# A change to a kernel

A Trainium2 kernel in raw Bass. Each change is traced through the code before it is run; then its result is given, and at the end why.

## The inputs

From the reference program:

~~~python
kernel_name = 'mk_adj_resnorm_d2_adj_r2_a6f018'
~~~

The reference program's inputs, by name, type and shape:

~~~text
x: float32 [16, 512, 128]
adj: float32 [512, 512]
L0_gnn_alpha_train: float32 [512]
L0_gnn_w: float32 [128, 128]
L0_gnn_d: float32 [128]
L0_gnn_fc_in_w: float32 [128, 128]
L0_gnn_fc_in_b: float32 [128]
L1_gnn_W1: float32 [256, 128]
L1_gnn_b1: float32 [256]
L1_gnn_g1: float32 [256]
L1_gnn_be1: float32 [256]
L1_gnn_W2: float32 [128, 256]
L1_gnn_b2: float32 [128]
L1_gnn_g2: float32 [128]
L1_gnn_be2: float32 [128]
~~~

## The kernel

This version passes the check below. Parts that the changes do not touch are left out, as marked.

~~~python
from contextlib import ExitStack
from math import comb
import concourse.bass as bass
from concourse import mybir
F32 = mybir.dt.float32
F16 = mybir.dt.float16
BF16 = mybir.dt.bfloat16
ALU = mybir.AluOpType
ACT = mybir.ActivationFunctionType
AX_X = mybir.AxisListType.X
EULER_STEPS = 8
DT = 1.0 / EULER_STEPS
EPS = 1e-5
X_SCALE = 2.0 ** 6
L_SCALE = 2.0 ** 10
C_SCALE = 2.0 ** 8
W_SCALE = 2.0 ** 8
G_SCALE = 2.0 ** 4
def resnorm_kernel(nc, x, adj, alpha, w, d, fc_w, fc_b, W1, b1, g1, be1, W2, b2, g2, be2, out):
    B, N, D = x.shape
    H = W1.shape[0]
    P = 128
    T = N // P
    HT = H // P
    GB = 4
    G = B // GB
    K3 = 3
    COEFS = EULER_STEPS + 1
    CW = D + 1
    NB = 8
    assert D == P and GB * P == N == 512 and K3 * K3 == COEFS and T == 4
    PLAN = ([("rows1", 7), ("m1_0", 1), ("wt", 0)] + [(f"m1_{t}", 1 + t) for t in range(1, T)] + [("r", 7), ("pow0", 2), ("pow1", 3)]
            + list(zip([f"m2_{t}" for t in range(T)], (0, 5, 6, 1)))
# ... lines 34 to 36 left out
               ("m3_0", 0), ("m3_1", 2), ("m3_2", 5), ("m3_3", 4), ("dinv", 6)]
            + list(zip([f"bias_{t}" for t in range(T)], (7, 3, 1, 5))))
    U = {name: n for n, (name, _) in enumerate(PLAN)}
    BANK = dict(PLAN)
    FORMER = {name: max([m for m in range(n) if PLAN[m][1] == b], default=None) for n, (name, b) in enumerate(PLAN)}
    Y_PLAN = [("p1a", 2), ("p4a", 0), ("p1b", 5), ("p4b", 7), ("p2a", 4), ("p2b", 3), ("p6a", 1), ("p7a", 6),
              ("p5a", 2), ("p6b", 5), ("p7b", 4), ("p3a", 3), ("p5b", 1), ("p3b", 6)]
    Y_READS = [("c11a", 2), ("c11b", 2), ("u2a", 1), ("u3a", 1), ("c21a", 1), ("c22a", 1), ("u2b", 1), ("u3b", 1),
               ("c21b", 1), ("c12a", 1), ("c22b", 1), ("c12b", 1)]
    Y_SPLIT = ["c11a", "c11b", "c21a", "c22a", "c21b", "c12a", "c22b", "c12b"]
    Y_LOW = {name: n + 1 - len(Y_SPLIT) for n, name in enumerate(Y_SPLIT)}
    BLOCKS = {"11": (0, 0), "12": (0, 1), "21": (1, 0), "22": (1, 1)}
    S2_ORDER = ("11", "12", "22", "21")
    S_BANK = {"c": {"11": 2, "12": 3, "22": 1, "21": 6}, "d": {"21": 0, "12": 2, "11": 5, "22": 3}}
    P_PLAN = {"c": [("p1c", 0), ("p2c", 2), ("p6c", 5), ("p7c", 4), ("p4c", 6), ("p5c", 7), ("p3c", 3)],
              "d": [("p1d", 4), ("p2d", 5), ("p6d", 6), ("p7d", 7), ("p4d", 0), ("p5d", 1), ("p3d", 2)]}
    G_PLAN = (Y_PLAN + list(zip([f"s2_{q}" for q in S2_ORDER], (0, 5, 4, 7))) + [("ec", 1)] + P_PLAN["c"]
              + P_PLAN["d"] + [("ed", 3)] + [(f"agg{b}", 4 + b) for b in range(GB)]
              + [(f"z{n}", n) for n in range(GB * HT)])
    G_READS = (Y_READS + [(f"s2_{q}", 1) for q in S2_ORDER]
               + [("p1c", 1), ("c11c", 1), ("u2c", 1), ("u3c", 1), ("c21c", 1), ("vc", 1), ("c22c", 1), ("c12c", 1)]
               + [("p1d", 1), ("c11d", 1), ("u2d", 1), ("u3d", 1), ("c21d", 1), ("vd", 1), ("c12d", 1), ("c22d", 1)]
               + [(f"agg{b}", 1) for b in range(GB)] + [(f"z{n}", 1) for n in range(GB * HT)])
    G_BANK = dict(G_PLAN)
    G_NTH = {name: n + 1 for n, (name, _) in enumerate(G_PLAN)}
    G_READ = {name: sum(k for _, k in G_READS[:n + 1]) for n, (name, _) in enumerate(G_READS)}
    PER = len(G_PLAN)
    HALF = NB // 2
    V_S = len(Y_PLAN)
    SETUP = len(PLAN) - V_S
    assert sum(k for _, k in Y_READS) == V_S and sum(k for _, k in G_READS) == PER
    LAST_IN = {k: max(n for n, (_, b) in enumerate(PLAN) if b == k) for k in range(NB)}
    S_FREED = {0: "c21a", 2: "c22a", 5: "u2b", 4: "u3b", 7: "c21b", 3: "c12a", 1: "c22b", 6: "c12b"}
    H_FREED = {0: "p1c", 2: "c11c", 5: "u2c", 4: "u3c", 6: "c21c", 7: "c22c", 1: "vc", 3: "c12c"}
    T_SCALE = 4.0
    CONSTS = 6
    STRIP = 32
    STACK = K3 * STRIP
    U_OUT = SETUP + G * PER
    U_FIN = U_OUT + B
    PAIRS = B // 2
    PLACES = NB // 2
    assert PAIRS == 2 * PLACES
    EARLY = B - GB
    TILES = B
    Z_SCALE = W_SCALE * X_SCALE
    ctx = ExitStack()
    with ctx:
        def sb(name, shape, dt=F32):
            return ctx.enter_context(nc.sbuf_tensor(name, shape, dt))
        def sem(name):
            return ctx.enter_context(nc.semaphore(name))
        banks = ctx.enter_context(nc.psum_tensor("banks", [P, NB, 512], F32))
        def room(name, cols=512):
            return banks[:, BANK[name], 0:cols]
        z_all = sb("z_all", [P, HT, B * N])
        x1_all = sb("x1_all", [P, G, 2, 2, GB, 2, D], F16)
        x1_kept = [nc.dram_tensor(f"x1_kept{g}", [P, 2 * T * GB * D], F16, kind="Internal").ap() for g in range(G)]
# ... lines 95 to 100 left out
        s2_x1 = sb("s2_x1", [P, 2, 2, GB, 2, D], F16)
# ... lines 102 to 128 left out
        agg = feats[:, 2]
# ... lines 130 to 133 left out
        QUARTER = GB * N
        def quarter(h, q):
            return z_all[:, h, q * QUARTER:(q + 1) * QUARTER]
        used = [0, 0, 0, 0]
        def place_view(n, cols):
            a = used[n]
            used[n] += cols
            assert used[n] <= QUARTER
            return quarter(*((0, 0), (1, 0), (1, 2), (0, 3))[n])[:, a:a + cols]
        def setup_view(cols):
            return place_view(next(n for n in range(3) if used[n] + cols <= QUARTER), cols)
        def early_view(cols):
            return place_view(3, cols)
# ... lines 147 to 191 left out
        h_block = {q: s01[:, 0, n] for n, q in enumerate(BLOCKS)}
        t_block = {q: s01[:, 1, n] for n, q in enumerate(BLOCKS)}
        def split_block(q, h):
            i, j = BLOCKS[q]
            return s2_flat.rearrange("p (h i j c) -> p h i j c", h=2, i=2, j=2)[:, h, i, j]
        def tile_rows(tile):
            return tile.rearrange("p (b c) -> p b c", b=2)
        def both_batches(rows):
            return rows.unsqueeze(1).broadcast_to((P, 2, 2 * D))
        def bias_block(i, k):
            return both_batches(bias[:, k, 2 * i:2 * i + 2, :].rearrange("p t d -> p (t d)"))
        def l3_block(i, j):
            return l3_sum[:, 2 * j:2 * j + 2, i * (N // 2):(i + 1) * (N // 2)]
        L3_PLACE = {3: l3_block(0, 0), 1: l3_block(1, 0), 2: l3_block(1, 1), 4: l3_block(0, 1)}
        B_SUMS = ((2, "22"), (3, "12"), (4, "21"), (1, "11"))
        B_PLACE = dict(B_SUMS)
        B_SPLIT = ("11", "21", "22")
        def x_block(i, j):
            return x_raw[:, 2 * j:2 * j + 2, 2 * i:2 * i + 2, :]
        def m_block(p, i):
            k, j = {1: (0, 0), 3: (0, 1), 2: (1, 1), 4: (1, 0)}[i]
            return m_sum[p][:, 2 * k:2 * k + 2, j * (N // 2):(j + 1) * (N // 2)]
        X_SUMS = ((1, x_block(1, 1)), (3, x_block(1, 0)), (2, x_block(0, 0)), (4, x_block(0, 1)))
        X_PLACE = dict(X_SUMS)
        X_NTH = {i: n + 1 for n, (i, _) in enumerate(X_SUMS)}
        X_ORDER = (2, 3, 1, 4)
        def halves(tile):
            return tile.rearrange("p (b n) -> p b n", b=2)
        def y_block(name, h):
            i, j, p = int(name[1]) - 1, int(name[2]) - 1, "ab".index(name[3])
            return feats[:, 1 + p, 2 * i:2 * i + 2, h, j * (N // 2):(j + 1) * (N // 2)]
# ... lines 223 to 235 left out
        bank_read = sem("bank_read")
# ... lines 237 to 285 left out
        x1_ready = sem("x1_ready")
        x1_hi = sem("x1_hi")
# ... lines 288 to 316 left out
        def _(sp):
# ... lines 318 to 330 left out
            def transpose_x():
                sp.dma_start(x_feats.rearrange("p h t b n -> p (h t b) n"),
                             x_nodes[:, :, :, :, :].rearrange("p h t b d -> p (h t b d)"),
                             transpose=True).then_inc(x_transposed, 16)
            def save_x1(g):
                sp.wait_ge(x1_lo, g * T + T)
                sp.dma_start(x1_kept[g], s2_flat).then_inc(x1_saved, 16)
# ... lines 338 to 348 left out
            sp.wait_ge(x1_saved, 16 * G)
            for g in range(G):
                sp.dma_start(x1_flat[:, g], x1_kept[g]).then_inc(x1_loaded, 16)
            for pair in range(PAIRS - 1):
                sp.wait_ge(fin_act, pair + 1)
                g, t = divmod(pair * 2, T)
                for j in range(2):
                    sp.dma_start(out_tiled[g, t + j], y_fin[:, pair % PLACES, j]).then_inc(stored[pair % PLACES], 16)
            sp.wait_ge(fin_act, PAIRS)
            sp.dma_start(out_tiled[G - 1, T - 2], y_fin[:, PLACES - 1, 0]).then_inc(last_stored, 16)
            sp.wait_ge(last_rows_ready, 1)
            sp.dma_start(out_tiled[G - 1, T - 1][:, GB // 2:GB], y_fin[:, PLACES - 1, 1, GB // 2:GB]).then_inc(last_stored, 16)
            for q in range(PLACES):
                sp.wait_ge(stored[q], 32 * (PAIRS // PLACES) - (32 if q == PLACES - 1 else 0))
            sp.wait_ge(last_stored, 16 * 3)
        LN_ORDER = ("11", "21", "12", "22")
        L3_ORDER = (2, 3, 4, 1)
        ROWS = 2 * GB
        FIN_STEPS = [(p, (0, ROWS)) for p in range(PAIRS - 2)] + [
            (PAIRS - 2, (0, GB)), (PAIRS - 2, (GB, ROWS)), (PAIRS - 1, (0, GB)), (PAIRS - 1, (GB, GB + 2)),
            (PAIRS - 1, (GB + 2, ROWS))]
        LATE_PAIRS = PAIRS - 2
        EPS_OUT = EPS * (G_SCALE * X_SCALE) ** 2
        FIN_DONE = {p: max(n for n, step in enumerate(FIN_STEPS) if step[0] == p) + 1 for p in range(PAIRS)}
        def out_place(n, b):
            k = HALF if n == TILES - 1 and b >= GB // 2 else (HALF + n) % NB
            return banks[:, k, b * D:(b + 1) * D]
        def out_banks(p):
            a = (HALF + 2 * p) % NB
            return banks[:, a:a + 2, :].rearrange("p b n -> p (b n)")
        act_order = ([f"m1_{t}" for t in range(T)] + [f"m2_{t}" for t in range(T)]
                     + [f"m2_whole_{t}" for t in range(T)] + [f"y1_{b}" for b in range(GB)] + [f"at_{t}" for t in range(T)] + ["w12"] + [f"y2_{b}" for b in range(GB)]
                     + [f"c{i}" for i in range(K3)] + ["u", "g"] + [f"m3_{t}" for t in range(T)])
        act_nth = {name: n + 1 for n, name in enumerate(act_order)}
        Y_ACT = ["p1a", "p1b"] + Y_SPLIT
        act_nth_v = {v: n + 1 for n, v in enumerate(
            Y_ACT + [f"agg{b}" for b in range(GB)] + [f"z{n}" for n in range(GB * HT)])}
        ACT_PER = len(act_nth_v)
        ACT_SETUP = len(act_order) - len(Y_ACT)
# ... lines 388 to 398 left out
            def block_sums(p):
                b11, b12, b21, b22 = (m_block(p, i) for i in (1, 3, 4, 2))
                pool.tensor_tensor(b11, b12, b11, ALU.subtract).then_inc(m_summed, 1)
                pool.wait_ge(m_summed, p * 4 + 1)
                pool.tensor_tensor(b12, b22, b12, ALU.subtract).then_inc(m_summed, 1)
                pool.wait_ge(m_summed, p * 4 + 2)
                pool.tensor_tensor(b22, b22, b11, ALU.subtract).then_inc(m_summed, 1)
                pool.wait_ge(m_summed, p * 4 + 3)
                pool.tensor_tensor(b21, b21, b22, ALU.subtract).then_inc(m_summed, 1)
# ... lines 408 to 415 left out
            def layernorm_columns(t, n):
                pool.wait_ge(ln_var, n + 1)
                pool.tensor_tensor(rstd[:, t, 0:GB], var[:, t, 0:GB], half[:, 0:GB], ALU.pow).then_inc(ln_rstd, 1)
                pool.wait_ge(ln_rstd, n + 1)
                pool.tensor_tensor(shift[:, t, 0:GB], neg_mean[:, t, 0:GB], rstd[:, t, 0:GB],
                                   ALU.mult).then_inc(ln_shift, 1)
            def x1_low(n, q, nth):
                pool.wait_ge(x1_hi, nth + 1)
                pool.tensor_tensor(split_block(q, 1), h_block[q], split_block(q, 0),
                                   ALU.subtract).then_inc(x1_lo, 1)
# ... lines 426 to 440 left out
            def block_low(blocks, q, nth):
                pool.wait_ge(b_hi, nth)
                pool.tensor_tensor(split_block(q, 1), blocks[q], split_block(q, 0), ALU.subtract).then_inc(b_lo, 1)
            def x_sums(g):
                a11, a12, a21, a22 = (X_PLACE[i] for i in (2, 4, 3, 1))
                pool.wait_ge(x_lo, g + 1)
                pool.tensor_tensor(a22, a21, a22, ALU.add).then_inc(x_summed, 1)
                pool.wait_ge(x_summed, g * 4 - 3)
                pool.tensor_tensor(a21, a11, a21, ALU.subtract).then_inc(x_summed, 1)
                pool.wait_ge(x_summed, g * 4 - 2)
                pool.tensor_tensor(a11, a22, a11, ALU.subtract).then_inc(x_summed, 1)
                pool.wait_ge(x_summed, g * 4 - 1)
                pool.tensor_tensor(a12, a12, a11, ALU.subtract).then_inc(x_summed, 1)
            def y_low(name, g):
                pool.wait_ge(act_read, g * ACT_PER + (ACT_SETUP + act_nth_v[name]))
                pool.tensor_tensor(y_block(name, 1), halves(y_sum[name]), y_block(name, 0),
                                   ALU.subtract).then_inc(y_lo, 1)
# ... lines 458 to 498 left out
        X_HALVES = (slice(0, T // 2), slice(T // 2, T))
        def carry_act(n):
            nc.scalar.activation(scratch[:, n:n + 1], half[:, 0:1], ACT.Copy)
        def carry_dve(n):
            nc.vector.memset(scratch[:, n:n + 1], 0.0)
        @block.scalar
        def _(act):
# ... lines 506 to 512 left out
            def x_high():
                for ts in X_HALVES:
                    act.activation(x_nodes[:, 0, ts], x_raw[:, ts], ACT.Copy, scale=X_SCALE).then_inc(x_hi, 1)
            def take(name, dst, scale=1.0, cols=512):
                act.wait_ge(matmuls_done, U[name] + 1)
                act.activation(dst, room(name, cols), ACT.Copy, scale=scale).then_inc(act_read, 1)
# ... lines 519 to 536 left out
            def block_sums_high(p):
                act.wait_ge(m_summed, p * 4 + 4)
                for i in range(1, 5):
                    act.activation(m_win[p][:, i - 1, 0], m_block(p, i), ACT.Copy).then_inc(m_win_hi, 1)
# ... lines 541 to 567 left out
            def group(g, first, last):
                u0 = g * PER + SETUP
                def hi_of(v, dst, scale):
                    act.wait_ge(matmuls_done, u0 + G_NTH[v])
                    act.activation(dst, banks[:, G_BANK[v], :], ACT.Copy, scale=scale).then_inc(act_read, 1)
                def x_win_high(n):
                    i = X_ORDER[n]
                    act.wait_ge(x_summed, g * 4 + (X_NTH[i] - 4))
                    act.activation(x_win[:, 0, i - 1], X_PLACE[i], ACT.Copy, scale=X_SCALE).then_inc(x_win_hi, 1)
                def p1_out(y):
                    act.wait_ge(matmuls_done, u0 + G_NTH["p1" + y])
                    act.activation(y_p1[y], banks[:, G_BANK["p1" + y], :], ACT.Copy,
                                   scale=1.0 / L_SCALE).then_inc(act_read, 1)
                def y_high(name):
                    act.wait_ge(bank_read, u0 + G_READ[name])
                    act.activation(y_block(name, 0), halves(y_sum[name]), ACT.Copy).then_inc(act_read, 1)
                if not first:
# ... lines 585 to 592 left out
                def block_high(blocks, q, ready):
                    act.wait_ge(bank_read, u0 + G_READ[ready])
                    act.activation(split_block(q, 0), blocks[q], ACT.Copy).then_inc(b_hi, 1)
                def b_win_high(places, i, nth):
                    act.wait_ge(b_summed, g * 8 + nth)
                    act.activation(b_win_flat[:, i - 1, 0], places[B_PLACE[i]], ACT.Copy).then_inc(b_win_hi, 1)
                block_high(h_block, "11", "s2_11")
                b_win_high(t_block, 2, 2)
                b_win_high(t_block, 3, 3)
                block_high(h_block, "21", "s2_21")
                b_win_high(t_block, 4, 4)
                b_win_high(t_block, 1, 1)
                block_high(h_block, "22", "s2_22")
                if first:
                    for i in L3_ORDER:
# ... lines 608 to 610 left out
                        act.wait_ge(ahat_f32, t + 1)
                        act.activation(ahat[:, 0, t, :], at_sb[:, t, :], ACT.Copy).then_inc(ahat_hi, 1)
                block_high(t_block, "11", "c11c")
                block_high(t_block, "21", "c21c")
                for i, nth in ((2, 6), (3, 7), (4, 8), (1, 5)):
                    b_win_high(h_block, i, nth)
                block_high(t_block, "22", "c12c")
                for n, q in enumerate(LN_ORDER):
                    act.wait_ge(ln_shift, g * T + (n + 1))
                    for r in range(GB):
                        row = h_block[q][:, r * D:(r + 1) * D]
                        ins = act.activation(row, row, ACT.Identity, scale=rstd[:, n, r:r + 1],
                                             bias=shift[:, n, r:r + 1])
                    ins.then_inc(x1_ready, 1)
                    act.wait_ge(x1_ready, g * T + (n + 1))
                    act.activation(split_block(q, 0), h_block[q], ACT.Copy).then_inc(x1_hi, 1)
                for b in range(GB):
                    if b == 2 and not last:
                        act.wait_ge(x_loaded, g * (16 * GB) + 32 * GB)
                        x_high()
                    hi_of(f"agg{b}", agg[:, b, 0, :], 1.0 / L_SCALE)
                for b in range(GB):
                    for h in range(HT):
                        z = f"z{b * HT + h}"
                        act.wait_ge(bank_read if last else matmuls_done, u0 + (G_READ if last else G_NTH)[z])
                        act.activation(z_all[:, h, bass.ds(g * (GB * N) + b * N, N)], banks[:, G_BANK[z], :],
                                       ACT.Copy).then_inc(act_read, 1)
                act.wait_ge(x1_saved, g * 16 + 16)
                carry_act(2)
            group(0, True, False)
            with act.Fori(1, G - 1) as g:
                group(g, False, False)
            group(G - 1, False, True)
            def relu(p, h, a, e):
                return act.activation(y_full[:, p % 2, h, a:e], z_all[:, h, p * 2 * N + a:p * 2 * N + e], ACT.Relu,
                                      scale=bnw[:, 4, h:h + 1], bias=bnw[:, 5, h:h + 1])
            def hidden(p):
                if p >= 2:
                    act.wait_ge(matmuls_done, U_OUT + 2 * (p - 2) + 2)
                for h in range(HT):
                    relu(p, h, 0, 2 * N).then_inc(y_full_ready, 2)
            def out_high(p):
                act.wait_ge(bank_read, U_OUT + 2 * p + 2)
                act.activation(o_split[:, p, 0, :], out_banks(p), ACT.Copy, scale=X_SCALE / Z_SCALE).then_inc(o_hi, 1)
# ... lines 655 to 667 left out
            def normalise(p, n):
                j, b = n // GB, n % GB
                return act.activation(y_fin[:, p % PLACES, j, b], out_place(2 * p + j, b), ACT.Copy,
                                      scale=rstd[:, p % PLACES, n:n + 1])
# ... lines 672 to 690 left out
        def _(dve):
            steps = [0]
            def step(ins):
                steps[0] += 1
                ins.then_inc(dve_step, 1)
                dve.wait_ge(dve_step, steps[0])
# ... lines 697 to 721 left out
            def lo_of(name, dst, scale=1.0, cols=512):
                dve.wait_ge(act_read, act_nth[name])
                dve.scalar_tensor_tensor(dst[1], room(name, cols), scale, dst[0], ALU.mult,
                                         ALU.subtract).then_inc(bank_read, 1)
# ... lines 726 to 772 left out
            def x_low(g):
                for n, ts in enumerate(X_HALVES):
                    dve.wait_ge(x_hi, g * 2 + (n + 1))
                    last = dve.scalar_tensor_tensor(x_nodes[:, 1, ts].rearrange("p t b d -> p (t b d)"),
                                                    x_raw[:, ts].rearrange("p t b d -> p (t b d)"), X_SCALE,
                                                    x_nodes[:, 0, ts].rearrange("p t b d -> p (t b d)"),
                                                    ALU.mult, ALU.subtract)
                last.then_inc(x_lo, 1)
            def power(t, p):
                lo_of(f"m{p + 1}_{t}", (m_pow[:, p, 0, t, :], m_pow[:, p, 1, t, :]), 1.0 / L_SCALE)
            def r_powers(n):
                dve.wait_ge(matmuls_done, U[f"pow{n}"] + 1)
                dve.tensor_copy(r_pow[:, (1 << n) * D:(2 << n) * D],
                                room(f"pow{n}", (1 << n) * D)).then_inc(bank_read, 1)
            def force(i):
                for j in range(EULER_STEPS - i):
                    last = dve.scalar_tensor_tensor(forced[:, j, 0:D], r_pow[:, (i - 1) * D:i * D], DT * comb(i + j, j),
                                                    forced[:, j, 0:D], ALU.mult, ALU.add)
                step(last)
            def y_low(name, i, b):
                lo_of(name, (feats[:, i, b, 0, :], feats[:, i, b, 1, :]), 1.0 / L_SCALE)
# ... lines 794 to 861 left out
            def bn_constants():
                for n, (gain, shift) in enumerate(((bn_in[:, 1, :], bn_in[:, 2, :]), (bn_in2[:, 1:2], bn_in2[:, 2:3]))):
                    for k, (v, scale) in enumerate(((gain, (X_SCALE, G_SCALE * Z_SCALE)[n]), (gain, X_SCALE * Z_SCALE), (shift, X_SCALE))):
                        last = dve.tensor_scalar(bn_const[:, n, k, 0:v.shape[1]], v, scale, None, ALU.mult)
                step(last)
            dve.wait_ge(m_win_lo, 4)
            def early_aggregate(parts, place):
                k = len(parts)
                for h, part in enumerate(parts):
                    last = dve.bn_aggr(bnmv[:, h, :], part[:, 0:EARLY].rearrange("p b s -> p (b s)"))
                step(last)
                dve.memset(place[..., 3:4], float(EARLY * N))
                dve.tensor_copy(place[..., 4:5], bnmv[:, 0:k, 0:1])
                step(dve.tensor_scalar(place[..., 5:6], bnmv[:, 0:k, 1:2], float(EARLY * N), None, ALU.mult))
            def aggregate(n, part):
                return dve.bn_aggr(bnmv[:, n, :], part.rearrange("p b s -> p (b s)")[:, EARLY * 6 - 3:B * 6])
            def group(g, first, last):
                u0 = g * PER + SETUP
                a0 = g * ACT_PER + ACT_SETUP
                if last:
                    dve.wait_ge(bank_read, u0)
                    early_aggregate([stats1[:, h] for h in range(HT)], stats1[:, :, EARLY - 1])
                def low(v, hi, lo, scale):
                    dve.wait_ge(act_read, a0 + act_nth_v[v])
                    dve.scalar_tensor_tensor(lo, banks[:, G_BANK[v], :], scale, hi, ALU.mult,
                                             ALU.subtract).then_inc(bank_read, 1)
                def x_win_low(n):
                    i = X_ORDER[n]
                    dve.wait_ge(x_win_hi, g * 4 + (n - 3))
                    dve.scalar_tensor_tensor(x_win[:, 1, i - 1], X_PLACE[i], X_SCALE, x_win[:, 0, i - 1], ALU.mult,
                                             ALU.subtract).then_inc(x_win_lo, 1)
                def add_product(dst, product, term, scale=1.0 / L_SCALE):
                    dve.wait_ge(matmuls_done, u0 + G_NTH[product])
                    return dve.scalar_tensor_tensor(dst, banks[:, G_BANK[product], :], scale, term, ALU.mult, ALU.add)
                def c11(y):
                    dve.wait_ge(act_read, a0 + act_nth_v["p1" + y])
                    add_product(y_sum["c11" + y], "p2" + y, y_p1[y]).then_inc(bank_read, 2)
                def u2(y):
                    add_product(y_u2[y], "p6" + y, y_p1[y]).then_inc(bank_read, 1)
                def u3(y):
                    dve.wait_ge(bank_read, u0 + G_READ["u2" + y])
                    add_product(y_u3[y], "p7" + y, y_u2[y]).then_inc(bank_read, 1)
                def c21(y):
                    dve.wait_ge(bank_read, u0 + G_READ["u3" + y])
                    add_product(y_sum["c21" + y], "p4" + y, y_u3[y]).then_inc(bank_read, 1)
                def u4_c22(p, y):
                    add_product(y_u2[y], "p5" + y, y_u2[y]).then_inc(u4_ready, 1)
                    add_product(y_sum["c22" + y], "p5" + y, y_u3[y]).then_inc(bank_read, 1)
                def c12(p, y):
                    dve.wait_ge(u4_ready, g * 2 + (p - 1))
                    add_product(y_sum["c12" + y], "p3" + y, y_u2[y]).then_inc(bank_read, 1)
                if not first:
                    for n in range(4):
# ... lines 915 to 927 left out
                def add_bias(dst, product, i, k, scale):
                    dve.wait_ge(matmuls_done, u0 + G_NTH[product])
                    return dve.scalar_tensor_tensor(tile_rows(dst), tile_rows(banks[:, G_BANK[product], :]), scale,
                                                    bias_block(i, k), ALU.mult, ALU.add)
                def b_sum(places, blocks, i, nth):
                    b, a = {1: (blocks["12"], blocks["11"]), 2: (blocks["22"], places["11"]),
                            3: (blocks["22"], blocks["12"]), 4: (blocks["21"], places["22"])}[i]
                    if i in (2, 4):
                        dve.wait_ge(b_summed, g * 8 + (nth - (1 if i == 2 else 2)))
                    dve.tensor_tensor(places[B_PLACE[i]], b, a, ALU.subtract).then_inc(b_summed, 1)
                def b_win_low(places, k):
                    for n, (i, q) in enumerate(B_SUMS):
                        dve.wait_ge(b_win_hi, g * 8 + (4 * k + n + 1))
                        dve.tensor_tensor(b_win_flat[:, i - 1, 1], places[q], b_win_flat[:, i - 1, 0],
                                          ALU.subtract).then_inc(b_win_lo, 1)
                def s2_out(q):
                    add_bias(h_block[q], "s2_" + q, BLOCKS[q][0], 2, 1.0 / (T_SCALE * C_SCALE)).then_inc(bank_read, 1)
                def read(name):
                    dve.wait_ge(bank_read, u0 + G_READ[name])
                def first_sums(blocks, y, k, scale):
                    dve.wait_ge(b_win_lo, g * 8 + (6 - 4 * k))
                    add_bias(blocks["12"], "p1" + y, 0, k, scale).then_inc(bank_read, 1)
                    read("p1" + y)
                    dve.wait_ge(b_win_lo, g * 8 + (8 - 4 * k))
                    add_product(blocks["11"], "p2" + y, blocks["12"], scale).then_inc(bank_read, 1)
                def u2_sum(blocks, y, scale):
                    add_product(blocks["12"], "p6" + y, blocks["12"], scale).then_inc(bank_read, 1)
                def u3_sum(blocks, y, k, scale):
                    read("u2" + y)
                    dve.tensor_tensor(tile_rows(blocks["22"]), tile_rows(blocks["12"]),
                                      both_batches(bias_step[:, k].rearrange("p t d -> p (t d)")),
                                      ALU.add).then_inc(u2_stepped, 1)
                    dve.wait_ge(u2_stepped, g * 2 + (2 - k))
                    add_product(blocks["22"], "p7" + y, blocks["22"], scale).then_inc(bank_read, 1)
                def c21_sum(blocks, y, scale):
                    read("u3" + y)
                    add_product(blocks["21"], "p4" + y, blocks["22"], scale).then_inc(bank_read, 1)
                def u4_sum(blocks, y, scale):
                    add_product(blocks["12"], "p5" + y, blocks["12"], scale).then_inc(u4_summed, 1)
                def c12_sum(blocks, y, k, scale):
                    dve.wait_ge(u4_summed, g * 2 + (2 - k))
                    add_product(blocks["12"], "p3" + y, blocks["12"], scale).then_inc(bank_read, 1)
                def layernorm(n, q, ready):
                    read(ready)
                    for r in range(GB):
                        final = dve.bn_stats(stats[:, n, r, :], h_block[q][:, r * D:(r + 1) * D])
                    final.then_inc(ln_stats, 1)
                    dve.wait_ge(ln_stats, g * T + (n + 1))
                    carry_dve(n)
                    for r in range(GB):
                        final = dve.bn_aggr(mv[:, n, r, :], stats[:, n, r, :])
                    final.then_inc(ln_mv, 1)
                    dve.wait_ge(ln_mv, g * T + (n + 1))
                    dve.tensor_scalar(neg_mean[:, n, 0:GB], mv[:, n, 0:GB, 0], -1.0, None, ALU.mult)
                    dve.tensor_scalar(var[:, n, 0:GB], mv[:, n, 0:GB, 1], X_SCALE ** -2, EPS,
                                      ALU.mult, ALU.add).then_inc(ln_var, 1)
# ... lines 984 to 1008 left out
                c21_sum(t_block, "c", scale)
                add_product(t_block["22"], "ec", t_block["22"], scale).then_inc(bank_read, 1)
                u4_sum(t_block, "c", scale)
                read("vc")
                add_product(t_block["22"], "p5c", t_block["22"], scale).then_inc(bank_read, 1)
                c12_sum(t_block, "c", 1, scale)
                read("c12c")
                b_sum(h_block, t_block, 1, 5)
                b_sum(h_block, t_block, 2, 6)
                b_sum(h_block, t_block, 3, 7)
                b_sum(h_block, t_block, 4, 8)
                b_win_low(h_block, 1)
                scale = 1.0 / C_SCALE
                first_sums(h_block, "d", 0, scale)
                layernorm(0, "11", "c11d")
                u2_sum(h_block, "d", scale)
                u3_sum(h_block, "d", 0, scale)
                c21_sum(h_block, "d", scale)
                layernorm(1, "21", "c21d")
                u4_sum(h_block, "d", scale)
                add_product(h_block["22"], "p5d", h_block["22"], scale).then_inc(bank_read, 1)
                c12_sum(h_block, "d", 0, scale)
                layernorm(2, "12", "c12d")
                read("vd")
                add_product(h_block["22"], "ed", h_block["22"], scale).then_inc(bank_read, 1)
                layernorm(3, "22", "c22d")
                if first:
                    bn_constants()
                for b in range(GB):
                    if b == 2 and not last:
                        x_low(g + 1)
                    low(f"agg{b}", agg[:, b, 0, :], agg[:, b, 1, :], 1.0 / L_SCALE)
                for b in range(GB):
                    for h in range(HT):
                        z = f"z{b * HT + h}"
                        if last:
                            dve.wait_ge(matmuls_done, u0 + G_NTH[z])
                        else:
                            dve.wait_ge(act_read, a0 + act_nth_v[z])
                        dve.bn_stats(stats1[:, h, g * GB + b, :], banks[:, G_BANK[z], :]).then_inc(bank_read, 1)
            group(0, True, False)
            with dve.Fori(1, G - 1) as g:
                group(g, False, False)
            group(G - 1, False, True)
            def centre_of(bn, n, bias_in):
                c2, c3 = (bnw[:, k, 0:n] for k in (2, 3))
                dve.wait_ge(bn_mv, bn)
                dve.tensor_scalar(bnw[:, 0, 0:n], bnmv[:, 0:n, 1], EPS * Z_SCALE ** 2, None, ALU.add).then_inc(bn_var, 1)
                step(dve.scalar_tensor_tensor(c2, bnmv[:, 0:n, 0], 1.0 / Z_SCALE, bias_in, ALU.mult, ALU.add))
                step(dve.tensor_tensor(c2, bias_in, c2, ALU.subtract))
                step(dve.tensor_tensor(c3, c2, bn_const[:, bn - 1, 1, 0:n], ALU.mult))
                dve.wait_ge(bn_rstd, bn)
            def offset_of(bn, h):
                return dve.scalar_tensor_tensor(bnw[:, 5, h:h + 1], bnw[:, 3, h:h + 1], bnw[:, 1, h:h + 1],
                                                bn_const[:, bn - 1, 2, h:h + 1], ALU.mult, ALU.add)
# ... lines 1064 to 1072 left out
            def out_stats(n):
                dve.wait_ge(matmuls_done, U_OUT + n + 1)
                dve.bn_stats(stats2[:, n, :], banks[:, (HALF + n) % NB, :]).then_inc(bank_read, 1)
            def out_low(p):
                dve.wait_ge(o_hi, p + 1)
                dve.scalar_tensor_tensor(o_split[:, p, 1, :], out_banks(p), X_SCALE / Z_SCALE, o_split[:, p, 0, :],
                                         ALU.mult, ALU.subtract).then_inc(o_saved, 1)
# ... lines 1080 to 1139 left out
        def _(pe):
            def free(name):
                if FORMER[name] is not None:
                    pe.wait_ge(bank_read, FORMER[name] + 1)
            def product(dst, sta, mov, first, last):
                pe.matmul(dst, sta[0], mov[0], start=first, stop=False)
                pe.matmul(dst, sta[0], mov[1], start=False, stop=False)
                return pe.matmul(dst, sta[1], mov[0], start=False, stop=last)
            def parts(f):
                return f(0), f(1)
            def warm(name, count):
                for _ in range(count):
                    pe.matmul(room(name), ident16[:], ident16[:].unsqueeze(1).broadcast_to((P, T, P)),
                              start=True, stop=True)
            def columns(name, rows, n):
                pe.transpose(room(name, n), rows[0:n, :], ident[0:n, 0:n]).then_inc(matmuls_done, 1)
            def r_powers(n):
                free(f"pow{n}")
                pe.wait_ge(bank_read, U[f"pow{n - 1}" if n else "r"] + 1)
                pe.matmul(room(f"pow{n}", (1 << n) * D), r_pow[:, ((1 << n) - 1) * D:(1 << n) * D],
                          r_pow[:, 0:(1 << n) * D], start=True, stop=True).then_inc(matmuls_done, 1)
            def power(name, m, k, p):
                return product(room(name), parts(lambda h: l_split[:, h, k, m * P:(m + 1) * P]),
                               parts(lambda h: m_pow[:, p - 1, h, k, :]), k == 0, k == T - 1)
            def y_product(name, b, p):
                free(name)
                for t in range(T):
                    mm = product(room(name), parts(lambda h: x_nodes[:, h, t, b, :]),
                                 parts(lambda h: m_pow[:, p, h, t, :]), t == 0, t == T - 1)
                mm.then_inc(matmuls_done, 1)
# ... lines 1170 to 1175 left out
            def scaled_block(m, t):
                pe.matmul(room(f"m1_{m}")[:, t * P:(t + 1) * P], adj_sb[:, t, m * P:(m + 1) * P], diag_a[:, t, :],
                          start=(t == (1 if m == 0 else 0)), stop=False)
# ... lines 1179 to 1186 left out
            for m in range(T):
# ... lines 1188 to 1190 left out
                pe.matmul(room(f"m1_{m}")[:, m * P:(m + 1) * P], l_sb[:, m, m * P:(m + 1) * P], ident[:],
                          start=False, stop=True).then_inc(matmuls_done, 1)
                if m == 0:
                    pe.wait_ge(w_loaded, 16)
                    pe.transpose(room("wt", D), w_sb, ident[:]).then_inc(matmuls_done, 1)
            for k in range(T):
# ... lines 1197 to 1204 left out
                if k == 0:
                    free("r")
                    pe.wait_ge(bank_read, U["wt"] + 1)
                    pe.matmul(room("r", D), wd_t, w_t, start=True, stop=True).then_inc(matmuls_done, 1)
                if k == 1:
                    r_powers(0)
# ... lines 1211 to 1275 left out
            for t in range(T):
# ... lines 1277 to 1279 left out
                pe.matmul(room(f"bias_{t}", K3 * D), u_rows[0:STACK, t * P:(t + 1) * P], g_rows[0:STACK, :],
                          start=True, stop=True).then_inc(matmuls_done, 1)
            def group(g, first):
                u0 = g * PER + SETUP
                def block_product(name, sta, mov):
                    dst = banks[:, G_BANK[name], :]
                    for b in range(2):
                        for k in range(2):
                            mm = product(dst[:, b * (N // 2):(b + 1) * (N // 2)], parts(lambda h: sta(h, k, b)),
                                         parts(lambda h: mov(h, k)), b == 0 and k == 0, b == 1 and k == 1)
                    mm.then_inc(matmuls_done, 1)
                def x_of(i, j):
                    return lambda h, k, b: x_nodes[:, h, 2 * j + k, 2 * i + b, :]
                def x_sum(i):
                    return lambda h, k, b: x_win[:, h, i - 1, k, b, :]
                def m_of(p, k0, j):
                    return lambda h, k: m_pow[:, p, h, 2 * k0 + k, j * (N // 2):(j + 1) * (N // 2)]
                def m_sum_of(p, i):
                    return lambda h, k: m_win[p][:, i - 1, h, k, :]
                def after(name):
                    pe.wait_ge(bank_read, u0 + G_READ[name])
                pe.wait_ge(x_lo, g + 1)
                if not first:
                    def former(n):
                        pe.wait_ge(bank_read, u0 + (n + 1 - NB))
                    pe.wait_ge(m_win_lo, 4)
                    pe.wait_ge(m_win_lo2, 4)
# ... lines 1307 to 1333 left out
                    block_product("p3b", x_sum(4), m_of(1, 1, 1))
                def s_block(q, k, b, alone):
                    i, j = BLOCKS[q]
                    for c, t in ((0, 0), (0, 1), (1, 0), (1, 1)):
                        at, n = 2 * c + t, 2 * i + t
                        for m in range(K3):
                            mm = product(banks[:, b, at * D:(at + 1) * D],
                                         parts(lambda h: feats[:, m, 2 * j + c, h, n * P:(n + 1) * P] if m else
                                               x_feats[:, h, n, 2 * j + c, :]),
                                         parts(lambda h: coef[:, m, h, k * D:(k + 1) * D]), at == 0 and m == 0,
                                         alone and at == 3 and m == K3 - 1)
                    return mm
                def free_bank(b):
                    if first:
                        pe.wait_ge(bank_read, LAST_IN[b] + 1)
                        for t in range(T):
                            if b == BANK[f"m3_{t}"]:
                                pe.wait_ge(l3_whole, t + 1)
                    else:
                        after(S_FREED[b])
                pe.wait_ge(x_transposed, g * 16 + 16)
                for q in S2_ORDER:
# ... lines 1356 to 1358 left out
                    else:
                        pe.wait_ge(y_lo, g * len(Y_SPLIT) + Y_LOW["c" + q[::-1] + "b"])
                    s_block(q, 2, G_BANK["s2_" + q], True).then_inc(matmuls_done, 1)
                if not first:
                    pe.wait_ge(y_lo, g * len(Y_SPLIT) + Y_LOW["c12b"])
# ... lines 1364 to 1368 left out
                def l3_product(name, alone, sta, mov):
                    dst = banks[:, G_BANK[name], :].rearrange("p (b t d) -> p b t d", b=2, t=2)
                    for t in range(2):
                        for k in range(2):
                            mm = product(dst[:, :, t, :], parts(lambda h: sta(h, k, t)),
                                         parts(lambda h: mov(h, k)), alone and t == 0 and k == 0, t == 1 and k == 1)
                    mm.then_inc(matmuls_done, 1)
                def l3_of(i, j):
                    return lambda h, k, t: m_pow[:, 2, h, 2 * j + k, (2 * i + t) * P:(2 * i + t + 1) * P]
                def l3_sum_of(n):
                    return lambda h, k, t: l3_win[:, n - 1, h, k, t * P:(t + 1) * P]
                def b_of(i, j):
                    return lambda h, k: s2_x1[:, h, i, 2 * j:2 * j + 2, k, :]
                def b_sum_of(n):
                    return lambda h, k: b_win[:, n - 1, h, :, k, :]
                pe.wait_ge(bank_read, u0 + G_READ["s2_11"])
                pe.wait_ge(b_lo, g * 6 + 1)
                l3_product("p1c", True, l3_of(0, 0), b_of(0, 0))
# ... lines 1387 to 1391 left out
                pe.wait_ge(b_win_lo, g * 8 + 1)
                l3_product("p6c", True, l3_sum_of(2), b_sum_of(2))
                after("s2_22")
                pe.wait_ge(b_win_lo, g * 8 + 2)
                l3_product("p7c", True, l3_sum_of(3), b_sum_of(3))
                pe.wait_ge(b_win_lo, g * 8 + 3)
                l3_product("p4c", False, l3_of(1, 1), b_sum_of(4))
                after("s2_21")
                pe.wait_ge(b_win_lo, g * 8 + 4)
                l3_product("p5c", True, l3_sum_of(1), b_sum_of(1))
                pe.wait_ge(b_lo, g * 6 + 3)
                l3_product("p3c", False, l3_sum_of(4), b_of(1, 1))
                for q in ("21", "12", "11"):
                    after(H_FREED[S_BANK["d"][q]])
                    s_block(q, 0, S_BANK["d"][q], False)
                pe.wait_ge(b_lo, g * 6 + 4)
                after(H_FREED[G_BANK["p1d"]])
                l3_product("p1d", True, l3_of(0, 0), b_of(0, 0))
                pe.wait_ge(b_lo, g * 6 + 5)
                l3_product("p2d", False, l3_of(0, 1), b_of(1, 0))
                after(H_FREED[G_BANK["p6d"]])
                pe.wait_ge(b_win_lo, g * 8 + 5)
                l3_product("p6d", True, l3_sum_of(2), b_sum_of(2))
                after(H_FREED[G_BANK["p7d"]])
                pe.wait_ge(b_win_lo, g * 8 + 6)
                l3_product("p7d", True, l3_sum_of(3), b_sum_of(3))
                pe.wait_ge(b_win_lo, g * 8 + 7)
                l3_product("p4d", False, l3_of(1, 1), b_sum_of(4))
                after(H_FREED[G_BANK["p5d"]])
                pe.wait_ge(b_win_lo, g * 8 + 8)
                l3_product("p5d", True, l3_sum_of(1), b_sum_of(1))
                pe.wait_ge(b_lo, g * 6 + 6)
                l3_product("p3d", False, l3_sum_of(4), b_of(1, 1))
                after(H_FREED[G_BANK["ed"]])
                s_block("22", 0, G_BANK["ed"], True).then_inc(matmuls_done, 1)
                pe.wait_ge(ahat_lo, T)
                for j in range(2):
                    bs = (2 * j, 2 * j + 1)
                    for i in range(2):
                        nth = g * T + (LN_ORDER.index(f"{i + 1}{j + 1}") + 1)
                        pe.wait_ge(x1_hi, nth)
                        for b in bs:
                            if i == 0:
                                after(("p1d", "c11d", "u2d", "u3d")[b])
                            for k in (2 * i, 2 * i + 1):
                                for h in range(2):
                                    pe.matmul(banks[:, G_BANK[f"agg{b}"], :], s2_x1[:, 0, i, b, k % 2, :], ahat[:, h, k, :],
                                              start=(k == 0 and h == 0), stop=False)
                        pe.wait_ge(x1_lo, nth)
                        for b in bs:
                            for k in (2 * i, 2 * i + 1):
                                mm = pe.matmul(banks[:, G_BANK[f"agg{b}"], :], s2_x1[:, 1, i, b, k % 2, :], ahat[:, 0, k, :],
                                               start=False, stop=k == T - 1)
                            if i == 1:
                                mm.then_inc(matmuls_done, 1)
                Z_FREED = ("c21d", "vd", "c12d", "c22d", "agg0", "agg1", "agg2", "agg3")
                for b in range(GB):
                    for h1 in range(HT):
                        n = b * HT + h1
                        after(Z_FREED[n])
                        after(f"agg{b}")
                        product(banks[:, G_BANK[f"z{n}"], :], parts(lambda h: w1t[:, h, h1 * P:(h1 + 1) * P]),
                                parts(lambda h: agg[:, b, h, :]), True, True).then_inc(matmuls_done, 1)
            group(0, True)
            with pe.Fori(1, G) as g:
                group(g, False)
            pe.wait_ge(bank_read, U_OUT)
            pe.wait_ge(act_read, ACT_SETUP + G * ACT_PER)
            def keep_warm(count):
                for _ in range(count):
                    pe.matmul(banks[:, NB - 1, :], ident16[:], ahat[:, 0, 0, :], start=True, stop=True)
            keep_warm(9)
            for n in range(B):
                p = n // 2
                if n % 2 == 0 and p >= PLACES:
                    pe.wait_ge(o_saved, p - PLACES + 1)
                for h in range(HT):
# ... lines 1469 to 1475 left out
            def residual(n):
                for h in range(2):
                    pe.matmul(banks[:, (HALF + n) % NB, :].rearrange("p (b d) -> p b d", b=GB), scaled_ident[:],
                              x1_all[:, n // T, h, n % T // 2, :, n % 2, :],
                              start=(h == 0), stop=False)
            def add_out(n, b, terms):
                c, at = n // T * 2 + b // 2, b % 2 * N + n % T * P
                for h, k in terms:
                    mm = pe.matmul(out_place(n, b), o_split[:, c, h, at:at + P], gain_diag[:, k, :], start=False,
                                   stop=False)
                return mm
            def shift_wide(h):
                return shift_diag[:, h, :].unsqueeze(1).broadcast_to((P, T, P))
            def add_shift_wide(n):
                for h in range(2):
                    mm = pe.matmul(banks[:, (HALF + n) % NB, :], scaled_ones[:], shift_wide(h), start=False, stop=h == 1)
                mm.then_inc(matmuls_done, 1)
            def add_shift(n):
                pe.matmul(banks[:, (HALF + n) % NB, :], scaled_ones[:], shift_rows, start=False,
                          stop=True).then_inc(matmuls_done, 1)
            def last_half(k, bs):
                cols = slice(bs[0] * D, (bs[-1] + 1) * D)
                for h in range(2):
                    pe.matmul(banks[:, k, cols].rearrange("p (b d) -> p b d", d=D), scaled_ident[:],
                              x1_all[:, G - 1, h, 1, bs[0]:bs[-1] + 1, 1, :], start=(h == 0),
                              stop=False)
                for b in bs:
                    add_out(TILES - 1, b, ALL)
                pe.matmul(banks[:, k, cols], scaled_ones[:], shift_rows[:, cols], start=False,
                          stop=True).then_inc(matmuls_done, 1)
            ALL = ((0, 0), (0, 1), (1, 0))
            pe.wait_ge(x1_loaded, 16 * G)
# ... lines 1508 to 1511 left out
            pe.wait_ge(affine_ready, 3)
            pe.matmul(banks[:, NB - 1, 0:1], ones[:], bnw[:, 5, 0:1], start=True, stop=True).then_inc(shift_summed, 1)
            pe.wait_ge(gain_ready, 1)
            for b in range(GB):
# ... lines 1516 to 1545 left out
_INS = ['x', 'adj', 'L0_gnn_alpha_train', 'L0_gnn_w', 'L0_gnn_d', 'L0_gnn_fc_in_w', 'L0_gnn_fc_in_b',
        'L1_gnn_W1', 'L1_gnn_b1', 'L1_gnn_g1', 'L1_gnn_be1', 'L1_gnn_W2', 'L1_gnn_b2', 'L1_gnn_g2', 'L1_gnn_be2']
def kernel(**inputs):
# ... lines 1549 to 1553 left out
    for name in _INS:
        a = _np.ascontiguousarray(inputs[name])
        arrays[f"in_{name}"] = a
        args.append(nc.dram_tensor(f"in_{name}", a.shape, mybir.dt.from_np(a.dtype), kind="ExternalInput").ap())
    out = nc.dram_tensor("out_0", arrays["in_x"].shape, F32, kind="ExternalOutput").ap()
# ... lines 1559 to 1562 left out
~~~

## The check

Each version is built for the chip and then run in the instruction-level simulator with its race detector on. The run must end, and the outputs must be finite and agree with the reference within bounds. A version can fail by a data race, a semaphore race, a deadlock, NaN or inf, wrong values, a read of memory that it has not written, or a refusal by the build. The simulator fills memory that was never written with NaN and refuses most reads of bytes that still belong to an earlier tile.

## Change 1, to the kernel above

~~~diff
--- before.py
+++ after.py
@@ -49,13 +49,13 @@
     S2_ORDER = ("11", "12", "22", "21")
     S_BANK = {"c": {"11": 2, "12": 3, "22": 1, "21": 6}, "d": {"21": 0, "12": 2, "11": 5, "22": 3}}
     P_PLAN = {"c": [("p1c", 0), ("p2c", 2), ("p6c", 5), ("p7c", 4), ("p4c", 6), ("p5c", 7), ("p3c", 3)],
-              "d": [("p1d", 4), ("p2d", 5), ("p6d", 6), ("p7d", 7), ("p4d", 0), ("p5d", 1), ("p3d", 2)]}
+              "d": [("p1d", 4), ("p2d", 5), ("p6d", 6), ("p7d", 7), ("p4d", 0), ("ed", 3), ("p5d", 1), ("p3d", 2)]}
     G_PLAN = (Y_PLAN + list(zip([f"s2_{q}" for q in S2_ORDER], (0, 5, 4, 7))) + [("ec", 1)] + P_PLAN["c"]
-              + P_PLAN["d"] + [("ed", 3)] + [(f"agg{b}", 4 + b) for b in range(GB)]
+              + P_PLAN["d"] + [(f"agg{b}", 4 + b) for b in range(GB)]
               + [(f"z{n}", n) for n in range(GB * HT)])
     G_READS = (Y_READS + [(f"s2_{q}", 1) for q in S2_ORDER]
                + [("p1c", 1), ("c11c", 1), ("u2c", 1), ("u3c", 1), ("c21c", 1), ("vc", 1), ("c22c", 1), ("c12c", 1)]
-               + [("p1d", 1), ("c11d", 1), ("u2d", 1), ("u3d", 1), ("c21d", 1), ("vd", 1), ("c12d", 1), ("c22d", 1)]
+               + [("p1d", 1), ("c11d", 1), ("u2d", 1), ("u3d", 1), ("c21d", 1), ("vd", 1), ("c22d", 1), ("c12d", 1)]
                + [(f"agg{b}", 1) for b in range(GB)] + [(f"z{n}", 1) for n in range(GB * HT)])
     G_BANK = dict(G_PLAN)
     G_NTH = {name: n + 1 for n, (name, _) in enumerate(G_PLAN)}
@@ -361,7 +361,7 @@
             for q in range(PLACES):
                 sp.wait_ge(stored[q], 32 * (PAIRS // PLACES) - (32 if q == PLACES - 1 else 0))
             sp.wait_ge(last_stored, 16 * 3)
-        LN_ORDER = ("11", "21", "12", "22")
+        LN_ORDER = ("11", "21", "22", "12")
         L3_ORDER = (2, 3, 4, 1)
         ROWS = 2 * GB
         FIN_STEPS = [(p, (0, ROWS)) for p in range(PAIRS - 2)] + [
@@ -623,6 +623,8 @@
                                              bias=shift[:, n, r:r + 1])
                     ins.then_inc(x1_ready, 1)
                     act.wait_ge(x1_ready, g * T + (n + 1))
+                    if q == "22":
+                        act.wait_ge(matmuls_done, u0 + G_NTH["p3d"])
                     act.activation(split_block(q, 0), h_block[q], ACT.Copy).then_inc(x1_hi, 1)
                 for b in range(GB):
                     if b == 2 and not last:
@@ -1025,13 +1027,13 @@
                 u3_sum(h_block, "d", 0, scale)
                 c21_sum(h_block, "d", scale)
                 layernorm(1, "21", "c21d")
+                add_product(h_block["22"], "ed", h_block["22"], scale).then_inc(bank_read, 1)
+                read("vd")
+                add_product(h_block["22"], "p5d", h_block["22"], scale).then_inc(bank_read, 1)
+                layernorm(2, "22", "c22d")
                 u4_sum(h_block, "d", scale)
-                add_product(h_block["22"], "p5d", h_block["22"], scale).then_inc(bank_read, 1)
                 c12_sum(h_block, "d", 0, scale)
-                layernorm(2, "12", "c12d")
-                read("vd")
-                add_product(h_block["22"], "ed", h_block["22"], scale).then_inc(bank_read, 1)
-                layernorm(3, "22", "c22d")
+                layernorm(3, "12", "c12d")
                 if first:
                     bn_constants()
                 for b in range(GB):
@@ -1417,34 +1419,34 @@
                 l3_product("p7d", True, l3_sum_of(3), b_sum_of(3))
                 pe.wait_ge(b_win_lo, g * 8 + 7)
                 l3_product("p4d", False, l3_of(1, 1), b_sum_of(4))
+                after(H_FREED[G_BANK["ed"]])
+                s_block("22", 0, G_BANK["ed"], True).then_inc(matmuls_done, 1)
                 after(H_FREED[G_BANK["p5d"]])
                 pe.wait_ge(b_win_lo, g * 8 + 8)
                 l3_product("p5d", True, l3_sum_of(1), b_sum_of(1))
                 pe.wait_ge(b_lo, g * 6 + 6)
                 l3_product("p3d", False, l3_sum_of(4), b_of(1, 1))
-                after(H_FREED[G_BANK["ed"]])
-                s_block("22", 0, G_BANK["ed"], True).then_inc(matmuls_done, 1)
                 pe.wait_ge(ahat_lo, T)
                 for j in range(2):
                     bs = (2 * j, 2 * j + 1)
-                    for i in range(2):
+                    for n, i in enumerate((0, 1) if j == 0 else (1, 0)):
                         nth = g * T + (LN_ORDER.index(f"{i + 1}{j + 1}") + 1)
                         pe.wait_ge(x1_hi, nth)
                         for b in bs:
-                            if i == 0:
+                            if n == 0:
                                 after(("p1d", "c11d", "u2d", "u3d")[b])
                             for k in (2 * i, 2 * i + 1):
                                 for h in range(2):
                                     pe.matmul(banks[:, G_BANK[f"agg{b}"], :], s2_x1[:, 0, i, b, k % 2, :], ahat[:, h, k, :],
-                                              start=(k == 0 and h == 0), stop=False)
+                                              start=(n == 0 and k == 2 * i and h == 0), stop=False)
                         pe.wait_ge(x1_lo, nth)
                         for b in bs:
                             for k in (2 * i, 2 * i + 1):
                                 mm = pe.matmul(banks[:, G_BANK[f"agg{b}"], :], s2_x1[:, 1, i, b, k % 2, :], ahat[:, 0, k, :],
-                                               start=False, stop=k == T - 1)
-                            if i == 1:
+                                               start=False, stop=n == 1 and k == 2 * i + 1)
+                            if n == 1:
                                 mm.then_inc(matmuls_done, 1)
-                Z_FREED = ("c21d", "vd", "c12d", "c22d", "agg0", "agg1", "agg2", "agg3")
+                Z_FREED = ("c21d", "c22d", "c12d", "vd", "agg0", "agg1", "agg2", "agg3")
                 for b in range(GB):
                     for h1 in range(HT):
                         n = b * HT + h1
~~~

### Trace

1. The diff, in order.
- P_PLAN/G_PLAN: "ed" (bank 3) moves from after p3d to between p4d and p5d in the `matmuls_done` numbering.
- G_READS: c22d now precedes c12d in the `bank_read` numbering.
- LN_ORDER becomes 11, 21, 22, 12; this touches stats, rstd and shift columns and the counts of x1_ready, x1_hi and x1_lo.
- ACT: adds `act.wait_ge(matmuls_done, u0 + G_NTH["p3d"])` before the high split of block 22 into s2_x1.
- DVE: the ed add and the p5d add on h_block["22"] and the layernorm of 22 move ahead of u4, c12 and the layernorm of 12.
- PE: s_block("22") for ed moves before p5d; for j=1 the agg loop takes i=1 first; start and stop follow n; Z_FREED swaps vd and c22d.

2. Does PE increment `matmuls_done` in the new plan order? The calls now run p1d, p2d, p6d, p7d, p4d, ed, p5d, p3d, then the agg and z products. The plan lists p1d, p2d, p6d, p7d, p4d, ed, p5d, p3d, agg0..3, z0..7. Each name has one increment, and PER is unchanged because one entry moved. The Trainium skill, on PSUM, states that matmuls start and complete in program order, so each count means its product is done.

3. Does DVE increment `bank_read` in the new order? The increments are p1d and c11d (first_sums), u2d, u3d, c21d, then ed's add (vd), p5d's add into h22 (c22d), and c12_sum (c12d). u4_sum increments u4_summed only. Taking p1d as count k, the rest run k+1 to k+7, with vd at k+5, c22d at k+6 and c12d at k+7, as listed.

4. Do the sums still read settled operands? c21_sum reads h22 as u3; `layernorm(1, "21", "c21d")` waits for c21d before ed's add overwrites h22. Ed's add increments vd, and `read("vd")` stands before the p5d add, so the read-modify-write pair on h22 has its wait. The p5d add gives c22d, which layernorm 2 waits on. For h12, u2_sum's write is waited on in u3_sum by `read("u2" + y)`, and u3's reading of h12 by u2_stepped. u4_sum then writes h12, c12_sum waits u4_summed, and layernorm 3 waits c12d. The total for h22 is u3 + ed + p5d, the former terms in another order of addition.

5. Can ed's earlier place overwrite bank 3 while it is read, or stall? It waits `after(H_FREED[G_BANK["ed"]])`, H_FREED[3] = "c12c", the last c read. p6d already waited b_win_lo g*8+5, and DVE makes that only after `read("c12c")`, so no new dependence arises. s_block for ed has start at its first matmul in bank 3, while p4d (bank 0), p5d (bank 1) and p3d (bank 2) live elsewhere, so no zero region is shared. p5d keeps its wait for vc, and the move takes away no wait.

6. Is s2_x1's block 22 overwritten while PE reads it? p3d reads `b_of(1, 1)`, that is s2_x1[:, h, 1, 2:4], exactly split_block("22"). Formerly the 22 layernorm waited on ed, which came after p3d. Now c22d needs only ed and p5d, both before p3d, so c22d alone would leave p3d's reads open. The added wait on p3d stands directly before the ACT write of part 0; Pool writes part 1 only after `pool.wait_ge(x1_hi, nth + 1)`, hence also after p3d. Block 11 is read by p1d and block 21 by p2d, both before c11d. Block 12 of s2_x1 is not read by any d product. The in-place normalise of h22 on ACT runs beside u4 and c12 on DVE, which touch only h12 and banks 1 and 2. Covered.

7. Could that ACT wait close a cycle? p3d needs b_lo g*6+6, whose high part ACT made earlier (`block_high(t_block, "22", "c12c")`), b_win_lo g*8+8, vc and c12c. None waits on a layernorm. PE reaches agg only after p3d. No cycle among the printed lines.

8. The agg loop by hand. j=0: i=0 (nth g*4+1), then i=1 (g*4+2). j=1: i=1 gives "22", index 2, so g*4+3; then i=0 gives "12", g*4+4. For b=2: n=0, k=2, h=0 has start; k=2,h=1, k=3 both h, the low parts k=2,3 accumulate; then n=1 with k=0,1, and stop at k=1 of the low pass. Each b has its own bank 4+b, so one start per bank. The bank waits moved to n==0: b=2 waits u2d (bank 6), b=3 u3d (bank 7). Increments come for agg0, agg1, agg2, agg3 in order. The index n is rebound later in the z loop only after this use.

9. Z_FREED. z1 goes to bank 1, which p5d's c22d add reads and u4_sum reads again afterwards. c22d is counted before u4_sum's read: can z1 collide? The next line is `after(f"agg{b}")`; for b=0 that needs agg0's `bank_read`, which DVE gives after c12d, and c12_sum itself waits u4_summed. So bank 1's last read is over. z0 (bank 0, c21d), z2 (bank 2, c12d) and z3 (bank 3, vd) match their readers.

10. Pool's loop over the layernorms, part of SP's waits for the next x and part of DVE's group are left out, so their literal indices cannot be checked. x_feats still has ed as its last s_block reader. agg lies in feats[:, 2], written after agg products that follow ed on PE. For the next group's s2_out into h_block, agg2 and agg3 already require all four x1_lo counts, and DVE reads them first.

11. The trip count changes nothing: in group 0, a middle g and G-1 the new waits use u0 or g*T offsets as the neighbours do. All names are defined, and no buffer or operand kind is new.

12. Weighing: the riskiest access is the early high split of block 22 against p3d, closed by the added `matmuls_done` wait; next is z1 on bank 1, closed by the agg0 wait. No printed line leads to a fault; the remaining doubt lies in the hidden Pool loop. The forecast is a pass.

Verdict before the run: it passes the check (chance of passing: 88 in 100).

### Result

The version passed the check. It also gave the right result on a Trainium2 chip.

## Why change 1 passed

A near version failed with a data race:

~~~text
RaceCondition: Single-core race (core 0)
WRITE(s2_x1) without proper synchronization with prior op READ(s2_x1) which is PE instruction #874, but this WRITE is only synchronized with PE instructions through #865.
Prior Instruction I-3545 :  PE Matmult out=[dt.float32@banks_set+1152:[[4096, 128], [256, 2], [1, 128]]] in=[dt.float16@s2_x1_set+1536:[[4096, 128], [256, 2], [1, 128]], dt.float16@x1_all_set+3712:[[16384, 128], [1, 128]]] start_tensor_calc=False stop_tensor_calc=False tile_size=(128, 128) tile_position=(0, 0) 
[cut]
~~~

From that version to this one:

~~~diff
--- before.py
+++ after.py
@@ -624,4 +624,6 @@
                     ins.then_inc(x1_ready, 1)
                     act.wait_ge(x1_ready, g * T + (n + 1))
+                    if q == "22":
+                        act.wait_ge(matmuls_done, u0 + G_NTH["p3d"])
                     act.activation(split_block(q, 0), h_block[q], ACT.Copy).then_inc(x1_hi, 1)
                 for b in range(GB):
~~~

The easiest place to break is `split_block("22", 0)` in `s2_x1`. The change takes block 22 through its layernorm on `c22d`, whose latest product is now p5d, while p3d follows p5d on PE and reads the same bytes as `b_of(1, 1)`. What keeps it right is `act.wait_ge(matmuls_done, u0 + G_NTH["p3d"])` directly before the ACT copy; Pool's `x1_low` write of part 1 waits for `x1_hi` after that copy.

The near version lacks those lines, and its message fits. With strides 2048, 1024, 256 and 128, offset 1536 in `s2_x1` is h=0, i=1, batches 2 and 3, k=0, so block 22's high part. Output offset 1152 is bank 2, column 128, the t=1 half of p3d. The message says the write was synchronised with PE only through #865 and not with the read #874, which is likely the state after p5d's increment. It does not print the writer; likely it is that ACT copy.

The rule comes from the message and the Trainium skill's architecture page: engines run in parallel and are ordered only by semaphores. Program order on PE does not bind ACT.

The trace in hindsight. Step 6 decided it: it found that c22d alone would leave p3d's reads open, and named the added wait that closes them.

One phrase there is too narrow: "c22d needs only ed and p5d". Block 22's sum starts from u3, which includes p7d, and DVE also counts p1d, p2d, p6d and p4d before it. All of these precede p3d, so the finding stands.

The counts recompute: vd k+5, c22d k+6, c12d k+7; agg waits g*4+1, +2, +3, +4. Step 10 left Pool's layernorm loop and part of SP open, since those lines are not printed; the pass settles those doubts for the run made.

To carry over. When a block's normalisation is moved ahead of a matmul that formerly came before it, list the remaining PE readers of the block's split buffer and check that the overwriting engine waits for the last of them, here p3d.
